# A change to a kernel

A Trainium2 kernel in raw Bass. Each change is traced through the code before it is run; then its result is given, and at the end why.

## The inputs

The reference program's inputs, by name, type and shape:

~~~text
r_dense_output: float32 [2048, 128]
ids: int32 [2048, 26]
tbl_0: float32 [125000, 128]
tbl_1: float32 [1000, 128]
tbl_2: float32 [1250, 128]
tbl_3: float32 [12500, 128]
tbl_4: float32 [1000, 128]
tbl_5: float32 [1250, 128]
tbl_6: float32 [12500, 128]
tbl_7: float32 [1250, 128]
tbl_8: float32 [1250, 128]
tbl_9: float32 [1250, 128]
tbl_10: float32 [1250, 128]
tbl_11: float32 [1250, 128]
tbl_12: float32 [12500, 128]
tbl_13: float32 [12500, 128]
tbl_14: float32 [1000, 128]
tbl_15: float32 [1250, 128]
tbl_16: float32 [1250, 128]
tbl_17: float32 [1250, 128]
tbl_18: float32 [12500, 128]
tbl_19: float32 [1250, 128]
tbl_20: float32 [12500, 128]
tbl_21: float32 [1000, 128]
tbl_22: float32 [1000, 128]
tbl_23: float32 [1250, 128]
tbl_24: float32 [12500, 128]
tbl_25: float32 [12500, 128]
W_top1: float32 [607, 512]
b_top1: float32 [512]
W_top2: float32 [512, 256]
b_top2: float32 [256]
W_top3: float32 [256, 1]
~~~

## The kernel

This version passes the check below.

~~~python
from contextlib import ExitStack
import numpy as np
import concourse.bass as bass
from concourse import mybir
F32 = mybir.dt.float32
F32R = mybir.dt.float32r
I32 = mybir.dt.int32
ALU = mybir.AluOpType
ACT = mybir.ActivationFunctionType
P = 128
BATCH = 2048
D = 128
VOCAB = [125000, 1000, 1250, 12500, 1000, 1250, 12500, 1250, 1250, 1250, 1250, 1250, 12500,
         12500, 1000, 1250, 1250, 1250, 12500, 1250, 12500, 1000, 1000, 1250, 12500, 12500]
TABLES = len(VOCAB)
F = TABLES + 1
H1, H2 = 512, 256
PICKED = sorted(range(TABLES), key=lambda f: VOCAB[f])[:7]
GATHERED = [f for f in range(TABLES) if f not in PICKED]
RP = 125
BLOCKS = [VOCAB[f] // RP for f in PICKED]
MAX_BLOCKS = max(BLOCKS)
ORDER = GATHERED + PICKED
TURNED = 1 + len(GATHERED)
TILE = 128
CHUNK = 256
TILES = CHUNK // TILE
CHUNKS = BATCH // CHUNK
QUAD = 4
QUADS = TURNED // QUAD
GROUP = 4
GF = GROUP * F
GROUPS = TILE // GROUP
UNIT = 4
UNITS = GROUPS // UNIT
GRAM_BANKS = 3
LENT = max(u for u in range(UNITS) if u % GRAM_BANKS == 2)
BANK = 512
NPICK = len(PICKED)
PAIRS_PICKED = -(-NPICK // 2)
STAGED = 4
HOTS = 3
HALF = F // 2
OFFSETS = [(c, 0, F - 1) for c in range(1, HALF + 1)] + [(HALF + 1, 0, HALF)]
PAIRS = sum(n for _, _, n in OFFSETS)
KP = 117
KSTEPS = PAIRS // KP
assert QUADS == 5 and H2 == 2 * P
assert TURNED % QUAD == 0 and GROUPS % UNIT == 0 and UNITS % GRAM_BANKS == 2 and PAIRS_PICKED % 2 == 0
assert PAIRS == KP * KSTEPS and all(VOCAB[f] % RP == 0 for f in PICKED)
def pair_runs():
    out, row = [], 0
    for c, f, n in OFFSETS:
        while n:
            take = min(n, KP - row % KP)
            out.append(((F + 1) * f + c, take, row // KP, row % KP))
            f, n, row = f + take, n - take, row + take
    return out
def pair_rows():
    index = {}
    for r in range(F):
        for s in range(r + 1, F):
            index[(r, s)] = D + len(index)
    feature = [0] + [f + 1 for f in ORDER]
    rows = []
    for q, n, _, _ in pair_runs():
        for j in range(n):
            r, s = divmod(q + (F + 1) * j, F)
            rows.append(index[tuple(sorted((feature[r], feature[s])))])
    return rows
def build(nc, dense, ids, ids_t, tables, w_pairs, w_dense, b1, w2, b2, w3, y_out):
    with ExitStack() as ctx:
        def sb(name, shape, dt=F32):
            return ctx.enter_context(nc.sbuf_tensor(name, shape, dt))
        def psum(name, shape):
            return ctx.enter_context(nc.psum_tensor(name, shape, F32))
        def sem(name):
            return ctx.enter_context(nc.semaphore(name))
        gram_dram = nc.dram_tensor("gram_scratch", (TILES, GROUP, F, F, GROUPS), F32, kind="Internal").ap()
        ident = sb("ident", [P, P])
        ids_sb = [sb(f"ids{t}", [P, TABLES], I32) for t in range(TILES)]
        rows_sb = [sb(f"rows{t}", [P, TURNED, D]) for t in range(TILES)]
        feat_sb = [sb(f"feat{t}", [P, GROUPS, GROUP, F]) for t in range(TILES)]
        gram_sb = [sb(f"gram{t}", [P, GF, GROUPS]) for t in range(TILES)]
        table_sb = [sb(f"table{i}", [RP, 2, BLOCKS[i], D], F32R) for i in range(NPICK)]
        picks_sb = sb("picks", [RP, NPICK, CHUNK], I32)
        row_id = {n: sb(f"row_id{n}", [P, n], I32) for n in sorted(set(BLOCKS))}
        hot_sb = [sb(f"hot{i}", [RP, MAX_BLOCKS, CHUNK], F32R) for i in range(HOTS)]
        pairs_sb = sb("pairs", [KP, KSTEPS, CHUNK])
        dense_sb = sb("dense_t", [P, CHUNK])
        h1_sb = sb("h1", [P, H1 // P, CHUNK])
        h2_sb = sb("h2", [P, H2 // P, CHUNK])
        y_sb = sb("y", [P, BATCH // TILE])
        y_rows = sb("y_rows", [BATCH // TILE, TILE])
        w_pairs_sb = sb("w_pairs_sb", [KP, KSTEPS, H1])
        w_dense_sb = sb("w_dense_sb", [P, 2, H1])
        w_dsum_sb = sb("w_dsum_sb", [P, H1])
        w2_sb = sb("w2_sb", [P, H1 // P, H2])
        w3_sb = sb("w3_sb", [P, H2 // P])
        b1_sb = sb("b1_sb", [P, H1 // P])
        b2_sb = sb("b2_sb", [P, H2 // P])
        turn_ps = [psum(f"turn{i}", [P, QUAD, TILE]) for i in range(2)]
        pick_ps = [psum(f"pickps{i}", [P, 2, CHUNK]) for i in range(2)]
        gram_ps = [psum(f"gramps{i}", [P, BANK]) for i in range(2)] + [pick_ps[0].rearrange("p i n -> p (i n)")]
        top_ps = [psum(f"top{i}", [P, BANK]) for i in range(2)]
        weights_in = sem("weights_in")
        ident_zero = sem("ident_zero")
        ident_ready = sem("ident_ready")
        staged = [sem(f"staged{i}") for i in range(STAGED)]
        split_high = sem("split_high")
        split_low = sem("split_low")
        ids_in = [sem(f"ids_in{t}") for t in range(TILES)]
        picks_in = sem("picks_in")
        dense_in = [sem(f"dense_in{t}") for t in range(TILES)]
        gathered = [[sem(f"gathered{t}_{q}") for q in range(QUADS)] for t in range(TILES)]
        turned = sem("turned")
        feat_act = sem("feat_act")
        feat_dve = sem("feat_dve")
        hot_made = sem("hot_made")
        picked = sem("picked")
        pick_out = sem("pick_out")
        gram_made = sem("gram_made")
        gram_out = sem("gram_out")
        scratch_in = [sem(f"scratch_in{t}") for t in range(TILES)]
        pairs_in = sem("pairs_in")
        pairs_last = sem("pairs_last")
        dense_copied = sem("dense_copied")
        top1_made = sem("top1_made")
        h1_ready = sem("h1_ready")
        top2_made = sem("top2_made")
        h2_ready = sem("h2_ready")
        top3_made = sem("top3_made")
        top_free = sem("top_free")
        y_turned = sem("y_turned")
        y_ready = sem("y_ready")
        y_written = sem("y_written")
        NB1, NB2 = H1 // P, H2 // P
        WEIGHTS = 6
        ACT_QUADS, DVE_QUADS = (QUADS + 1) // 2, QUADS // 2
        runs = pair_runs()
        CALL_A, CALL_B = CHUNKS - 1, CHUNKS
        def columns(call):
            if isinstance(call, int) and call >= CALL_A:
                return slice(TILE * (call - CALL_A), TILE * (call - CALL_A + 1)), TILE
            return slice(0, CHUNK), CHUNK
        def slots_of(q):
            return [f for f in range(QUAD * q, QUAD * q + QUAD) if f > 0]
        def started(c):
            return not isinstance(c, int) or c > 0
        def feat_out(t, q):
            return feat_sb[t][:, :, :, QUAD * q:QUAD * q + QUAD].rearrange("p n s f -> p f s n")
        def feat_in(q):
            return turn_ps[q % 2][:].rearrange("p f (s n) -> p f s n", s=GROUP)
        def last_user(i):
            return max(k for k in range(NPICK) if k % HOTS == i % HOTS)
        def stage(i, n):
            flat = gram_sb[i % STAGED // 2].rearrange("p q n -> p (q n)")
            at = i % 2 * MAX_BLOCKS * D
            return flat[0:RP, at:at + n * D].rearrange("p (j d) -> p j d", d=D)
        block = ctx.enter_context(nc.Block())
        @block.sync
        def _(sp):
            def load_ids(t, c):
                sp.dma_start(ids_sb[t][:], ids[bass.ds(c * CHUNK + t * TILE, TILE), :]).then_inc(ids_in[t], 16)
            def load_dense(t, c):
                sp.dma_start(rows_sb[t][:, 0, :],
                             dense[bass.ds(c * CHUNK + t * TILE, TILE), :]).then_inc(dense_in[t], 16)
            def load_picks(c):
                sp.dma_start(picks_sb[:], ids_t[:, bass.ds(c * CHUNK, CHUNK)].unsqueeze(0)
                             .to_broadcast([RP, NPICK, CHUNK])).then_inc(picks_in, 16)
            def load_table(i):
                sp.dma_start(stage(i, BLOCKS[i]), tables[PICKED[i]].rearrange("(p j) d -> p j d", p=RP)
                             ).then_inc(staged[i % STAGED], 16)
            def next_tile(t, c):
                landed = sp.to_reg(16 * QUAD * c) if started(c - 1) else 16 * QUAD
                landed0 = sp.to_reg(16 * (QUAD - 1) * c) if started(c - 1) else 16 * (QUAD - 1)
                sp.wait_ge(ids_in[t], 16)
                for q in range(1, QUADS):
                    sp.wait_ge(gathered[t][q], landed)
                sp.wait_ge(gathered[t][0], landed0)
                load_ids(t, c)
                freed = QUADS * (TILES * (c - 1) + t) + 1
                if started(c - 1):
                    freed = sp.to_reg(freed)
                sp.wait_ge(dense_in[t], 16)
                sp.wait_ge(turned, freed)
                load_dense(t, c)
            def next_picks(c):
                made = NPICK * c if isinstance(c, int) else sp.to_reg(NPICK * c)
                sp.wait_ge(picks_in, 16)
                sp.wait_ge(hot_made, made)
                load_picks(c)
            def write_gram(t, c):
                sp.wait_ge(gram_out, UNITS * (TILES * c + t + 1))
                for s in range(GROUP):
                    sp.dma_start(gram_dram[t, s].rearrange("f g n -> f (g n)"),
                                 gram_sb[t][F * s:F * s + F, F * s:F * s + F, :]
                                 .rearrange("p g n -> p (g n)")).then_inc(scratch_in[t], 16)
            def read_pairs(c):
                for t in range(TILES):
                    sp.wait_ge(scratch_in[t], 16 * GROUP)
                    sp.wait_ge(scratch_in[t], 16 * GROUP * (c + 1))
                flat = gram_dram.rearrange("t s f g n -> (f g) (t s) n")
                for q, n, k, row in runs:
                    sp.dma_start(pairs_sb[row:row + n, k, :].rearrange("p (u n) -> p u n", n=GROUPS),
                                 flat[q:q + (F + 1) * (n - 1) + 1:F + 1]).then_inc(pairs_in, 16)
            def chunk(c, last):
                read = 16 * len(runs) * c if isinstance(c, int) else sp.to_reg(16 * len(runs) * c)
                write_gram(1, c - 1)
                read_pairs(c - 1)
                if not last:
                    next_tile(0, c + 1)
                    next_picks(c + 1)
                    next_tile(1, c + 1)
                sp.wait_ge(scratch_in[0], 16)
                sp.wait_ge(pairs_in, read)
                write_gram(0, c)
            def read_tile_pairs(t, done):
                sp.wait_ge(top1_made, NB1 * (CHUNKS - 1))
                sp.wait_ge(scratch_in[t], 16 * GROUP * CHUNKS)
                flat = gram_dram[t].rearrange("s f g n -> (f g) s n")
                for q, n, k, row in runs:
                    sp.dma_start(pairs_sb[row:row + n, k, TILE * t:TILE * t + TILE]
                                 .rearrange("p (s n) -> p s n", n=GROUPS),
                                 flat[q:q + (F + 1) * (n - 1) + 1:F + 1]).then_inc(done, 16)
            load_ids(0, 0)
            load_picks(0)
            load_table(0)
            load_table(1)
            load_ids(1, 0)
            load_table(2)
            load_table(3)
            load_dense(0, 0)
            for i in range(STAGED, NPICK):
                sp.wait_ge(split_low, i - STAGED + 1)
                load_table(i)
            load_dense(1, 0)
            sp.dma_start(w_pairs_sb[:], w_pairs.rearrange("(k p) n -> p k n", p=KP)).then_inc(weights_in, 16)
            sp.dma_start(w_dense_sb[:], w_dense.rearrange("(k p) n -> p k n", p=P)).then_inc(weights_in, 16)
            sp.dma_start(w2_sb[:], w2.rearrange("(k p) n -> p k n", p=P)).then_inc(weights_in, 16)
            sp.dma_start(w3_sb[:], w3).then_inc(weights_in, 16)
            sp.dma_start(b1_sb[:], b1).then_inc(weights_in, 16)
            sp.dma_start(b2_sb[:], b2).then_inc(weights_in, 16)
            next_picks(1)
            next_tile(0, 1)
            write_gram(0, 0)
            next_tile(1, 1)
            with sp.Fori(1, CHUNKS - 1) as c:
                chunk(c, False)
            chunk(CHUNKS - 1, True)
            read_tile_pairs(0, pairs_in)
            write_gram(1, CHUNKS - 1)
            read_tile_pairs(1, pairs_last)
            sp.wait_ge(y_ready, 1)
            sp.dma_start(y_out, y_rows[:]).then_inc(y_written, 16)
            sp.wait_ge(y_written, 16)
        @block.gpsimd
        def _(pool):
            def chunk(c):
                for t in range(TILES):
                    pool.wait_ge(ids_in[t], 16 * (c + 1))
                    for q in range(QUADS):
                        if started(c):
                            freed = pool.to_reg(QUADS * (TILES * (c - 1) + t) + q + 1)
                            pool.wait_ge(ids_in[t], 16)
                            pool.wait_ge(turned, freed)
                        for f in slots_of(q):
                            table = ORDER[f - 1]
                            nc.gpsimd.indirect_dma_start(
                                out=rows_sb[t][:, f, :], out_offset=None, in_=tables[table][:, :],
                                in_offset=bass.IndirectOffsetOnAxis(ap=ids_sb[t][:, table:table + 1], axis=0),
                            ).then_inc(gathered[t][q], 16)
            for n in row_id:
                nc.gpsimd.iota(row_id[n][:], pattern=[[1, n]], base=0, channel_multiplier=n).then_inc(ident_ready, 1)
            nc.gpsimd.memset(ident[:], 0.0).then_inc(ident_zero, 1)
            pool.wait_ge(ident_zero, 1)
            nc.gpsimd.affine_select(out=ident[:], in_=ident[:], compare_op=ALU.not_equal, fill=1.0, base=0,
                                    pattern=[[-1, P]], channel_multiplier=1).then_inc(ident_ready, 1)
            chunk(0)
            with pool.Fori(1, CHUNKS) as c:
                chunk(c)
        @block.tensor
        def _(pe):
            def transposes(t, c, q):
                tile = TILES * c + t
                if q == 0:
                    pe.wait_ge(dense_in[t], 16 * (c + 1))
                pe.wait_ge(gathered[t][q], 16 * len(slots_of(q)) * (c + 1))
                before = (ACT_QUADS if q % 2 == 0 else DVE_QUADS) * tile + q // 2
                if not isinstance(before, int) or before > 0:
                    pe.wait_ge(feat_act if q % 2 == 0 else feat_dve, before)
                for j in range(QUAD):
                    last = nc.tensor.transpose(turn_ps[q % 2][:, j, :], rows_sb[t][:, QUAD * q + j, :], ident[:])
                last.then_inc(turned, 1)
            def pick(i, c):
                pe.wait_ge(hot_made, NPICK * c + i + 1)
                if not started(c):
                    pe.wait_ge(split_low, i + 1)
                before = PAIRS_PICKED * c + i // 2 - 1
                if i % 2 == 0 and (started(c) or before > 0):
                    pe.wait_ge(pick_out, before)
                if i == 0 and started(c):
                    pe.wait_ge(gram_out, UNITS * (TILES * c - 1) + LENT + 1)
                for j in range(BLOCKS[i]):
                    for half in range(2):
                        last = nc.tensor.matmul(pick_ps[i // 2 % 2][:, i % 2, :], table_sb[i][:, half, j, :],
                                                hot_sb[i % HOTS][:, j, :], start=(j == 0 and half == 0),
                                                stop=(j == BLOCKS[i] - 1 and half == 1))
                last.then_inc(picked, 1)
            def gram(t, c, u):
                tile = TILES * c + t
                if u == 0:
                    pe.wait_ge(feat_act, ACT_QUADS * (tile + 1))
                    pe.wait_ge(feat_dve, DVE_QUADS * (tile + 1))
                    pe.wait_ge(pick_out, PAIRS_PICKED * (c + 1))
                before = UNITS * tile + (u - GRAM_BANKS + 1 if u >= GRAM_BANKS else u - 1)
                if u >= GRAM_BANKS or (u < 2 and (not isinstance(before, int) or before > 0)):
                    pe.wait_ge(gram_out, before)
                for j in range(UNIT):
                    x = feat_sb[t][:, UNIT * u + j].rearrange("p s f -> p (s f)")
                    last = nc.tensor.matmul(gram_ps[u % GRAM_BANKS][0:GF, GF * j:GF * j + GF], x, x, start=True, stop=True)
                last.then_inc(gram_made, 1)
            def layer1(call, m):
                cols, n = columns(call)
                if m == 0:
                    if isinstance(call, int) and call == CALL_B:
                        pe.wait_ge(pairs_last, 16 * len(runs))
                    else:
                        pe.wait_ge(pairs_in, 16 * len(runs) * (call + 1))
                        pe.wait_ge(dense_copied, TILES * (call + 1))
                    pe.wait_ge(top_free, call + 1)
                if m >= 2:
                    pe.wait_ge(h1_ready, NB1 * call + m - 1)
                ps = top_ps[m % 2][:, 0:n]
                for k in range(KSTEPS):
                    nc.tensor.matmul(ps, w_pairs_sb[:, k, P * m:P * m + P], pairs_sb[:, k, cols],
                                     start=(k == 0), stop=False)
                nc.tensor.matmul(ps, w_dsum_sb[:, P * m:P * m + P], dense_sb[:, cols],
                                 start=False, stop=True).then_inc(top1_made, 1)
            def layer2(call, m):
                cols, n = columns(call)
                ps = top_ps[m % 2][:, 0:n]
                for k in range(NB1):
                    if m == 0:
                        pe.wait_ge(h1_ready, NB1 * call + max(k, 2) + 1)
                    elif k == 0:
                        pe.wait_ge(h1_ready, NB1 * (call + 1))
                    last = nc.tensor.matmul(ps, w2_sb[:, k, P * m:P * m + P], h1_sb[:, k, cols],
                                            start=(k == 0), stop=(k == NB1 - 1))
                last.then_inc(top2_made, 1)
            def layer3(call):
                cols, n = columns(call)
                pe.wait_ge(h2_ready, NB2 * (call + 1))
                for t in range(n // TILE):
                    at = cols.start + TILE * t
                    for k in range(NB2):
                        last = nc.tensor.matmul(top_ps[0][:, t:t + 1], h2_sb[:, k, at:at + TILE],
                                                w3_sb[:, k:k + 1], start=(k == 0), stop=(k == NB2 - 1))
                last.then_inc(top3_made, 1)
            def gram_b_and_picks(c):
                for u in range(UNITS):
                    gram(1, c - 1, u)
                for i in range(NPICK):
                    pick(i, c)
                    if i > 0 and i <= QUADS:
                        transposes(0, c, i - 1)
            pe.wait_ge(ident_ready, 1 + len(row_id))
            for i in range(NPICK):
                pick(i, 0)
            for q in range(QUADS):
                transposes(0, 0, q)
            for u in range(UNITS):
                gram(0, 0, u)
            for q in range(QUADS):
                transposes(1, 0, q)
            pe.wait_ge(weights_in, 16 * WEIGHTS)
            with pe.Fori(1, CHUNKS - 1) as c:
                gram_b_and_picks(c)
                for m in range(NB1):
                    layer1(c - 1, m)
                transposes(1, c, 0)
                layer2(c - 1, 0)
                transposes(1, c, 1)
                layer2(c - 1, 1)
                transposes(1, c, 2)
                transposes(1, c, 3)
                layer3(c - 1)
                transposes(1, c, 4)
                for u in range(UNITS):
                    gram(0, c, u)
            c = CHUNKS - 1
            gram_b_and_picks(c)
            for u in range(UNITS):
                gram(0, c, u)
            for m in range(NB1):
                layer1(c - 1, m)
            for q in range(QUADS):
                transposes(1, c, q)
            for u in range(UNITS):
                gram(1, c, u)
            layer2(c - 1, 0)
            layer2(c - 1, 1)
            layer3(c - 1)
            for call in (CALL_A, CALL_B):
                for m in range(NB1):
                    layer1(call, m)
                layer2(call, 0)
                layer2(call, 1)
                layer3(call)
            pe.wait_ge(top_free, 1 + CHUNKS + 1)
            nc.tensor.transpose(top_ps[1][0:BATCH // TILE, 0:TILE], y_sb[:], ident[:]).then_inc(y_turned, 1)
        @block.scalar
        def _(act):
            def copy_quad(t, c, q):
                tile = TILES * c + t
                if q == 0 and started(c):
                    act.wait_ge(dense_copied, TILES * (c - 1) + t + 1)
                act.wait_ge(turned, QUADS * tile + q + 1)
                nc.scalar.copy(feat_out(t, q), feat_in(q)).then_inc(feat_act, 1)
            def copy_picked(k, c):
                n = min(2, NPICK - 2 * k)
                act.wait_ge(picked, NPICK * c + min(2 * k + 2, NPICK))
                for t in range(TILES):
                    at = TURNED + 2 * k
                    last = nc.scalar.copy(
                        feat_sb[t][:, :, :, at:at + n].rearrange("p n s f -> p f s n"),
                        pick_ps[k % 2][:, 0:n, TILE * t:TILE * t + TILE].rearrange("p f (s n) -> p f s n", s=GROUP))
                last.then_inc(pick_out, 1)
            def copy_gram(t, c, u):
                if u == 0 and started(c):
                    act.wait_ge(scratch_in[t], 16 * GROUP * c)
                if u == 0 and not started(c):
                    act.wait_ge(split_low, NPICK)
                act.wait_ge(gram_made, UNITS * (TILES * c + t) + u + 1)
                nc.scalar.copy(gram_sb[t][0:GF, :, UNIT * u:UNIT * u + UNIT].rearrange("p q n -> p n q"),
                               gram_ps[u % GRAM_BANKS][0:GF, 0:UNIT * GF].rearrange("p (n q) -> p n q", q=GF)
                               ).then_inc(gram_out, 1)
            def layer1(call, m):
                cols, n = columns(call)
                act.wait_ge(top1_made, NB1 * call + m + 1)
                nc.scalar.activation(h1_sb[:, m, cols], top_ps[m % 2][:, 0:n], ACT.Relu,
                                     bias=b1_sb[:, m:m + 1]).then_inc(h1_ready, 1)
            def gram_b_and_picks(c):
                for u in range(UNITS):
                    copy_gram(1, c - 1, u)
                for i in range(NPICK):
                    if i % 2 == 1 or i == NPICK - 1:
                        copy_picked(i // 2, c)
                    if i > 0 and i <= QUADS and i % 2 == 1:
                        copy_quad(0, c, i - 1)
            for i in range(NPICK):
                act.wait_ge(staged[i % STAGED], 16 * (i // STAGED + 1))
                nc.scalar.copy(table_sb[i][:, 0], stage(i, BLOCKS[i])).then_inc(split_high, 1)
            for k in range(PAIRS_PICKED):
                copy_picked(k, 0)
            act.wait_ge(weights_in, 16 * WEIGHTS)
            for q in range(0, QUADS, 2):
                copy_quad(0, 0, q)
            for u in range(UNITS):
                copy_gram(0, 0, u)
            for q in range(0, QUADS, 2):
                copy_quad(1, 0, q)
            with act.Fori(1, CHUNKS - 1) as c:
                gram_b_and_picks(c)
                for m in range(NB1):
                    layer1(c - 1, m)
                for q in range(0, QUADS, 2):
                    copy_quad(1, c, q)
                for u in range(UNITS):
                    copy_gram(0, c, u)
            c = CHUNKS - 1
            gram_b_and_picks(c)
            for u in range(UNITS):
                copy_gram(0, c, u)
            for m in range(NB1):
                layer1(c - 1, m)
            for q in range(0, QUADS, 2):
                copy_quad(1, c, q)
            for u in range(UNITS):
                copy_gram(1, c, u)
            for call in (CALL_A, CALL_B):
                for m in range(NB1):
                    layer1(call, m)
        @block.vector
        def _(dve):
            def one_hot(i, c):
                if i == 0:
                    dve.wait_ge(picks_in, 16 * (c + 1))
                before = NPICK * (c - 1) + last_user(i) + 1 if i < HOTS else NPICK * c + i - HOTS + 1
                if started(c) or i >= HOTS:
                    dve.wait_ge(picked, before)
                for j in range(BLOCKS[i]):
                    last = nc.vector.tensor_scalar(hot_sb[i % HOTS][:, j, :], picks_sb[:, i, :],
                                                   row_id[BLOCKS[i]][0:RP, j:j + 1], None, ALU.is_equal)
                last.then_inc(hot_made, 1)
            def copy_quad(t, c, q):
                dve.wait_ge(turned, QUADS * (TILES * c + t) + q + 1)
                nc.vector.tensor_copy(feat_out(t, q), feat_in(q)).then_inc(feat_dve, 1)
            def dense_copies(c):
                dve.wait_ge(feat_act, ACT_QUADS * (TILES * c + 1) + 1)
                for t in range(TILES):
                    nc.vector.tensor_copy(
                        dense_sb[:, TILE * t:TILE * t + TILE].rearrange("p (s n) -> p s n", s=GROUP),
                        feat_sb[t][:, :, :, 0].rearrange("p n s -> p s n")).then_inc(dense_copied, 1)
            def layer2(call, m):
                cols, n = columns(call)
                dve.wait_ge(top2_made, NB2 * call + m + 1)
                nc.vector.tensor_scalar(h2_sb[:, m, cols], top_ps[m % 2][:, 0:n], b2_sb[:, m:m + 1], 0.0,
                                        ALU.add, ALU.max).then_inc(h2_ready, 1)
            def layer3(call):
                cols, n = columns(call)
                at = (CHUNKS - 1) * TILES + cols.start // TILE if n < CHUNK else call * TILES
                dve.wait_ge(top3_made, call + 1)
                nc.vector.tensor_copy(y_sb[:, bass.ds(at, n // TILE)],
                                      top_ps[0][:, 0:n // TILE]).then_inc(top_free, 1)
            def picks(c):
                for i in range(HOTS, NPICK):
                    one_hot(i, c)
                    if i % 2 == 0:
                        copy_quad(0, c, i - HOTS)
            dve.wait_ge(ident_ready, 1 + len(row_id))
            for i in range(NPICK):
                dve.wait_ge(split_high, i + 1)
                nc.vector.tensor_tensor(table_sb[i][:, 1], stage(i, BLOCKS[i]), table_sb[i][:, 0],
                                        ALU.subtract).then_inc(split_low, 1)
                one_hot(i, 0)
            dve.wait_ge(weights_in, 16 * WEIGHTS)
            nc.vector.tensor_tensor(w_dsum_sb[:], w_dense_sb[:, 0, :], w_dense_sb[:, 1, :],
                                    ALU.add).then_inc(top_free, 1)
            for q in range(1, QUADS, 2):
                copy_quad(0, 0, q)
            for i in range(HOTS):
                one_hot(i, 1)
            for q in range(1, QUADS, 2):
                copy_quad(1, 0, q)
            dense_copies(0)
            with dve.Fori(1, CHUNKS - 1) as c:
                picks(c)
                layer2(c - 1, 0)
                copy_quad(1, c, 1)
                layer2(c - 1, 1)
                copy_quad(1, c, 3)
                layer3(c - 1)
                dense_copies(c)
                for i in range(HOTS):
                    one_hot(i, c + 1)
            c = CHUNKS - 1
            picks(c)
            copy_quad(1, c, 1)
            copy_quad(1, c, 3)
            dense_copies(c)
            for call in (c - 1, CALL_A, CALL_B):
                layer2(call, 0)
                layer2(call, 1)
                layer3(call)
            dve.wait_ge(y_turned, 1)
            nc.vector.tensor_copy(y_rows[:], top_ps[1][0:BATCH // TILE, 0:TILE]).then_inc(y_ready, 1)
def kernel(**inputs):
    import concourse.bacc as bacc
    from concourse.bass_utils import run_bass_kernel_spmd
    def column_blocks(a):
        return np.ascontiguousarray(np.asarray(a).reshape(-1, P).T)
    w1 = np.asarray(inputs["W_top1"])
    ids = np.ascontiguousarray(inputs["ids"])
    arrays = {
        "dense": np.ascontiguousarray(inputs["r_dense_output"]),
        "ids": ids,
        "ids_t": np.ascontiguousarray(ids.T[PICKED]),
        "w_pairs": np.ascontiguousarray(w1[np.array(pair_rows())]),
        "w_dense": np.concatenate([w1[:D], w1[D + PAIRS:]]),
        "b1": column_blocks(inputs["b_top1"]),
        "w2": np.ascontiguousarray(inputs["W_top2"]),
        "b2": column_blocks(inputs["b_top2"]),
        "w3": column_blocks(inputs["W_top3"]),
    }
    for f in range(TABLES):
        arrays[f"tbl_{f}"] = np.ascontiguousarray(inputs[f"tbl_{f}"])
    nc = bacc.Bacc("TRN2", target_bir_lowering=False, num_devices=1)
    ap = {n: nc.dram_tensor(n, a.shape, mybir.dt.from_np(a.dtype), kind="ExternalInput").ap()
          for n, a in arrays.items()}
    y = nc.dram_tensor("y_out", (BATCH // TILE, TILE), F32, kind="ExternalOutput").ap()
    build(nc, ap["dense"], ap["ids"], ap["ids_t"], [ap[f"tbl_{f}"] for f in range(TABLES)], ap["w_pairs"],
          ap["w_dense"], ap["b1"], ap["w2"], ap["b2"], ap["w3"], y)
    result = run_bass_kernel_spmd(nc, [arrays], core_ids=[0])
    return result.results[0]["y_out"].reshape(BATCH, 1)
~~~

## The check

Each version is built for the chip and then run in the instruction-level simulator with its race detector on. The run must end, and the outputs must be finite and agree with the reference within bounds. A version can fail by a data race, a semaphore race, a deadlock, NaN or inf, wrong values, a read of memory that it has not written, or a refusal by the build. The simulator fills memory that was never written with NaN and refuses most reads of bytes that still belong to an earlier tile. The race detector takes semaphore waits and drains, with what follows from them, as order. Queue order serves between TensorE's matmuls and transposes, except in the row-tile case below; on another engine it does not order a compute instruction's write after an earlier compute instruction's read, whatever the distance. It also counts as data races, when nothing orders them, two engines on one PSUM bank and 32-partition quadrant, reads included; two matmuls from different row tiles of one tiling mode into one bank and quadrant; and two Pool instructions in which different Q7 cores both read or both write the same 16 partitions, the cores being counted from each operand's start partition. A wait on an engine's compute instruction covers its earlier compute instructions. Most reads of SBUF or PSUM bytes last written under another tensor's name are refused, padding included.

## Change 1, to the kernel above

~~~diff
--- before.py
+++ after.py
@@ -45,8 +45,9 @@
 PAIRS = sum(n for _, _, n in OFFSETS)
 KP = 117
 KSTEPS = PAIRS // KP
-assert QUADS == 5 and H2 == 2 * P
+assert QUADS == 5 and H2 == 2 * P and UNITS > 2 * KSTEPS
 assert TURNED % QUAD == 0 and GROUPS % UNIT == 0 and UNITS % GRAM_BANKS == 2 and PAIRS_PICKED % 2 == 0
+assert NPICK == STAGED + 3
 assert PAIRS == KP * KSTEPS and all(VOCAB[f] % RP == 0 for f in PICKED)
 def pair_runs():
     out, row = [], 0
@@ -85,15 +86,20 @@
         table_sb = [sb(f"table{i}", [RP, 2, BLOCKS[i], D], F32R) for i in range(NPICK)]
         picks_sb = sb("picks", [RP, NPICK, CHUNK], I32)
         row_id = {n: sb(f"row_id{n}", [P, n], I32) for n in sorted(set(BLOCKS))}
-        hot_sb = [sb(f"hot{i}", [RP, MAX_BLOCKS, CHUNK], F32R) for i in range(HOTS)]
-        pairs_sb = sb("pairs", [KP, KSTEPS, CHUNK])
+        hot_sb = [sb(f"hot{i}", [RP, max(BLOCKS[i::HOTS]), CHUNK], F32R) for i in range(HOTS)]
+        pairs_raw = sb("pairs_raw", [KP, KSTEPS, CHUNK])
+        pairs_sb = sb("pairs", [KP, 2, KSTEPS, CHUNK], F32R)
         dense_sb = sb("dense_t", [P, CHUNK])
         h1_sb = sb("h1", [P, H1 // P, CHUNK])
         h2_sb = sb("h2", [P, H2 // P, CHUNK])
         y_sb = sb("y", [P, BATCH // TILE])
         y_rows = sb("y_rows", [BATCH // TILE, TILE])
-        w_pairs_sb = sb("w_pairs_sb", [KP, KSTEPS, H1])
-        w_dense_sb = sb("w_dense_sb", [P, 2, H1])
+        w_pairs_sb = sb("w_pairs_sb", [KP, 2, KSTEPS, H1], F32R)
+        w_pairs_stage = gram_sb[1].rearrange("p q n -> p (q n)")[
+            0:KP, MAX_BLOCKS * D:MAX_BLOCKS * D + KSTEPS * H1].rearrange("p (k n) -> p k n", k=KSTEPS)
+        w_dense_stage = h1_sb.rearrange("p k n -> p (k n)").rearrange("p (k n) -> p k n", k=2)
+        w_pairs_last = rows_sb[0].rearrange("p f d -> p (f d)")[0:KP, 0:KSTEPS * H1].rearrange(
+            "p (k n) -> p k n", k=KSTEPS)
         w_dsum_sb = sb("w_dsum_sb", [P, H1])
         w2_sb = sb("w2_sb", [P, H1 // P, H2])
         w3_sb = sb("w3_sb", [P, H2 // P])
@@ -124,6 +130,11 @@
         scratch_in = [sem(f"scratch_in{t}") for t in range(TILES)]
         pairs_in = sem("pairs_in")
         pairs_last = sem("pairs_last")
+        pairs_high = sem("pairs_high")
+        pairs_low = sem("pairs_low")
+        w_high = sem("w_high")
+        w_low = sem("w_low")
+        w_last_in = sem("w_last_in")
         dense_copied = sem("dense_copied")
         top1_made = sem("top1_made")
         h1_ready = sem("h1_ready")
@@ -200,27 +211,31 @@
                 for t in range(TILES):
                     sp.wait_ge(scratch_in[t], 16 * GROUP)
                     sp.wait_ge(scratch_in[t], 16 * GROUP * (c + 1))
+                if started(c):
+                    split = KSTEPS * c if isinstance(c, int) else sp.to_reg(KSTEPS * c)
+                    sp.wait_ge(pairs_low, split)
                 flat = gram_dram.rearrange("t s f g n -> (f g) (t s) n")
                 for q, n, k, row in runs:
-                    sp.dma_start(pairs_sb[row:row + n, k, :].rearrange("p (u n) -> p u n", n=GROUPS),
+                    sp.dma_start(pairs_raw[row:row + n, k, :].rearrange("p (u n) -> p u n", n=GROUPS),
                                  flat[q:q + (F + 1) * (n - 1) + 1:F + 1]).then_inc(pairs_in, 16)
             def chunk(c, last):
                 read = 16 * len(runs) * c if isinstance(c, int) else sp.to_reg(16 * len(runs) * c)
-                write_gram(1, c - 1)
-                read_pairs(c - 1)
                 if not last:
                     next_tile(0, c + 1)
                     next_picks(c + 1)
-                    next_tile(1, c + 1)
                 sp.wait_ge(scratch_in[0], 16)
                 sp.wait_ge(pairs_in, read)
                 write_gram(0, c)
+                if not last:
+                    next_tile(1, c + 1)
+                    write_gram(1, c)
+                    read_pairs(c)
             def read_tile_pairs(t, done):
-                sp.wait_ge(top1_made, NB1 * (CHUNKS - 1))
+                sp.wait_ge(pairs_low, KSTEPS * (CHUNKS - 1))
                 sp.wait_ge(scratch_in[t], 16 * GROUP * CHUNKS)
                 flat = gram_dram[t].rearrange("s f g n -> (f g) s n")
                 for q, n, k, row in runs:
-                    sp.dma_start(pairs_sb[row:row + n, k, TILE * t:TILE * t + TILE]
+                    sp.dma_start(pairs_raw[row:row + n, k, TILE * t:TILE * t + TILE]
                                  .rearrange("p (s n) -> p s n", n=GROUPS),
                                  flat[q:q + (F + 1) * (n - 1) + 1:F + 1]).then_inc(done, 16)
             load_ids(0, 0)
@@ -235,8 +250,8 @@
                 sp.wait_ge(split_low, i - STAGED + 1)
                 load_table(i)
             load_dense(1, 0)
-            sp.dma_start(w_pairs_sb[:], w_pairs.rearrange("(k p) n -> p k n", p=KP)).then_inc(weights_in, 16)
-            sp.dma_start(w_dense_sb[:], w_dense.rearrange("(k p) n -> p k n", p=P)).then_inc(weights_in, 16)
+            sp.dma_start(w_pairs_stage, w_pairs.rearrange("(k p) n -> p k n", p=KP)).then_inc(weights_in, 16)
+            sp.dma_start(w_dense_stage, w_dense.rearrange("(k p) n -> p k n", p=P)).then_inc(weights_in, 16)
             sp.dma_start(w2_sb[:], w2.rearrange("(k p) n -> p k n", p=P)).then_inc(weights_in, 16)
             sp.dma_start(w3_sb[:], w3).then_inc(weights_in, 16)
             sp.dma_start(b1_sb[:], b1).then_inc(weights_in, 16)
@@ -245,9 +260,13 @@
             next_tile(0, 1)
             write_gram(0, 0)
             next_tile(1, 1)
+            write_gram(1, 0)
+            read_pairs(0)
             with sp.Fori(1, CHUNKS - 1) as c:
                 chunk(c, False)
             chunk(CHUNKS - 1, True)
+            sp.wait_ge(turned, QUADS * (TILES * (CHUNKS - 1) + 1))
+            sp.dma_start(w_pairs_last, w_pairs.rearrange("(k p) n -> p k n", p=KP)).then_inc(w_last_in, 16)
             read_tile_pairs(0, pairs_in)
             write_gram(1, CHUNKS - 1)
             read_tile_pairs(1, pairs_last)
@@ -322,19 +341,30 @@
                 last.then_inc(gram_made, 1)
             def layer1(call, m):
                 cols, n = columns(call)
+                tail = n < CHUNK
                 if m == 0:
-                    if isinstance(call, int) and call == CALL_B:
+                    if not tail:
+                        pe.wait_ge(pairs_low, KSTEPS * (call + 1))
+                    elif call == CALL_A:
+                        pe.wait_ge(w_last_in, 16)
+                        pe.wait_ge(pairs_in, 16 * len(runs) * CHUNKS)
+                    else:
                         pe.wait_ge(pairs_last, 16 * len(runs))
-                    else:
-                        pe.wait_ge(pairs_in, 16 * len(runs) * (call + 1))
+                    if not tail or call == CALL_A:
                         pe.wait_ge(dense_copied, TILES * (call + 1))
                     pe.wait_ge(top_free, call + 1)
                 if m >= 2:
                     pe.wait_ge(h1_ready, NB1 * call + m - 1)
                 ps = top_ps[m % 2][:, 0:n]
                 for k in range(KSTEPS):
-                    nc.tensor.matmul(ps, w_pairs_sb[:, k, P * m:P * m + P], pairs_sb[:, k, cols],
-                                     start=(k == 0), stop=False)
+                    if tail:
+                        nc.tensor.matmul(ps, w_pairs_last[:, k, P * m:P * m + P], pairs_raw[:, k, cols],
+                                         start=(k == 0), stop=False)
+                        continue
+                    for w_half, x_half in ((0, 0), (0, 1), (1, 0)):
+                        nc.tensor.matmul(ps, w_pairs_sb[:, w_half, k, P * m:P * m + P],
+                                         pairs_sb[:, x_half, k, :],
+                                         start=(k == 0 and w_half == x_half), stop=False)
                 nc.tensor.matmul(ps, w_dsum_sb[:, P * m:P * m + P], dense_sb[:, cols],
                                  start=False, stop=True).then_inc(top1_made, 1)
             def layer2(call, m):
@@ -376,18 +406,18 @@
             pe.wait_ge(weights_in, 16 * WEIGHTS)
             with pe.Fori(1, CHUNKS - 1) as c:
                 gram_b_and_picks(c)
+                transposes(1, c, 0)
+                transposes(1, c, 1)
+                for u in range(UNITS):
+                    gram(0, c, u)
                 for m in range(NB1):
                     layer1(c - 1, m)
-                transposes(1, c, 0)
+                transposes(1, c, 2)
                 layer2(c - 1, 0)
-                transposes(1, c, 1)
                 layer2(c - 1, 1)
-                transposes(1, c, 2)
                 transposes(1, c, 3)
+                transposes(1, c, 4)
                 layer3(c - 1)
-                transposes(1, c, 4)
-                for u in range(UNITS):
-                    gram(0, c, u)
             c = CHUNKS - 1
             gram_b_and_picks(c)
             for u in range(UNITS):
@@ -431,6 +461,8 @@
                     act.wait_ge(scratch_in[t], 16 * GROUP * c)
                 if u == 0 and not started(c):
                     act.wait_ge(split_low, NPICK)
+                    if t == 1:
+                        act.wait_ge(w_low, 1)
                 act.wait_ge(gram_made, UNITS * (TILES * c + t) + u + 1)
                 nc.scalar.copy(gram_sb[t][0:GF, :, UNIT * u:UNIT * u + UNIT].rearrange("p q n -> p n q"),
                                gram_ps[u % GRAM_BANKS][0:GF, 0:UNIT * GF].rearrange("p (n q) -> p n q", q=GF)
@@ -440,6 +472,15 @@
                 act.wait_ge(top1_made, NB1 * call + m + 1)
                 nc.scalar.activation(h1_sb[:, m, cols], top_ps[m % 2][:, 0:n], ACT.Relu,
                                      bias=b1_sb[:, m:m + 1]).then_inc(h1_ready, 1)
+            def split_pairs(c, k):
+                if k == 0:
+                    act.wait_ge(pairs_in, 16 * len(runs) * (c + 1))
+                nc.scalar.copy(pairs_sb[:, 0, k, :], pairs_raw[:, k, :]).then_inc(pairs_high, 1)
+            def gram_a_and_split(c):
+                for u in range(UNITS):
+                    copy_gram(0, c, u)
+                    if u % 2 == 0 and u > 0:
+                        split_pairs(c - 1, u // 2 - 1)
             def gram_b_and_picks(c):
                 for u in range(UNITS):
                     copy_gram(1, c - 1, u)
@@ -454,6 +495,7 @@
             for k in range(PAIRS_PICKED):
                 copy_picked(k, 0)
             act.wait_ge(weights_in, 16 * WEIGHTS)
+            nc.scalar.copy(w_pairs_sb[:, 0], w_pairs_stage).then_inc(w_high, 1)
             for q in range(0, QUADS, 2):
                 copy_quad(0, 0, q)
             for u in range(UNITS):
@@ -462,16 +504,15 @@
                 copy_quad(1, 0, q)
             with act.Fori(1, CHUNKS - 1) as c:
                 gram_b_and_picks(c)
+                copy_quad(1, c, 0)
+                gram_a_and_split(c)
                 for m in range(NB1):
                     layer1(c - 1, m)
-                for q in range(0, QUADS, 2):
-                    copy_quad(1, c, q)
-                for u in range(UNITS):
-                    copy_gram(0, c, u)
+                copy_quad(1, c, 2)
+                copy_quad(1, c, 4)
             c = CHUNKS - 1
             gram_b_and_picks(c)
-            for u in range(UNITS):
-                copy_gram(0, c, u)
+            gram_a_and_split(c)
             for m in range(NB1):
                 layer1(c - 1, m)
             for q in range(0, QUADS, 2):
@@ -513,6 +554,11 @@
                 dve.wait_ge(top3_made, call + 1)
                 nc.vector.tensor_copy(y_sb[:, bass.ds(at, n // TILE)],
                                       top_ps[0][:, 0:n // TILE]).then_inc(top_free, 1)
+            def split_pairs(c):
+                for k in range(KSTEPS):
+                    dve.wait_ge(pairs_high, KSTEPS * c + k + 1)
+                    nc.vector.tensor_tensor(pairs_sb[:, 1, k, :], pairs_raw[:, k, :], pairs_sb[:, 0, k, :],
+                                            ALU.subtract).then_inc(pairs_low, 1)
             def picks(c):
                 for i in range(HOTS, NPICK):
                     one_hot(i, c)
@@ -525,8 +571,11 @@
                                         ALU.subtract).then_inc(split_low, 1)
                 one_hot(i, 0)
             dve.wait_ge(weights_in, 16 * WEIGHTS)
-            nc.vector.tensor_tensor(w_dsum_sb[:], w_dense_sb[:, 0, :], w_dense_sb[:, 1, :],
+            nc.vector.tensor_tensor(w_dsum_sb[:], w_dense_stage[:, 0, :], w_dense_stage[:, 1, :],
                                     ALU.add).then_inc(top_free, 1)
+            dve.wait_ge(w_high, 1)
+            nc.vector.tensor_tensor(w_pairs_sb[:, 1], w_pairs_stage, w_pairs_sb[:, 0],
+                                    ALU.subtract).then_inc(w_low, 1)
             for q in range(1, QUADS, 2):
                 copy_quad(0, 0, q)
             for i in range(HOTS):
@@ -536,8 +585,9 @@
             dense_copies(0)
             with dve.Fori(1, CHUNKS - 1) as c:
                 picks(c)
+                copy_quad(1, c, 1)
+                split_pairs(c - 1)
                 layer2(c - 1, 0)
-                copy_quad(1, c, 1)
                 layer2(c - 1, 1)
                 copy_quad(1, c, 3)
                 layer3(c - 1)
@@ -546,6 +596,7 @@
                     one_hot(i, c + 1)
             c = CHUNKS - 1
             picks(c)
+            split_pairs(c - 1)
             copy_quad(1, c, 1)
             copy_quad(1, c, 3)
             dense_copies(c)
~~~

### Trace

**Step 1. The hunks, in order.**
- Asserts: UNITS > 2*KSTEPS and NPICK == STAGED + 3.
- Buffers: `hot_sb[i]` is sized per slot. New are `pairs_raw` (F32) and `pairs_sb` (two F32R halves). `w_pairs_sb` gets two F32R halves, and `w_dense_sb` is gone.
- Aliases: `w_pairs_stage` in `gram_sb[1]`, `w_dense_stage` in `h1_sb`, `w_pairs_last` in `rows_sb[0]`.
- Semaphores: pairs_high, pairs_low, w_high, w_low, w_last_in.
- SP: `read_pairs` targets `pairs_raw` and waits on pairs_low. `chunk` is reordered, the tail reads wait on pairs_low, weights go to the stages, and a second load of w_pairs is added.
- PE: layer1 uses three F32R products, or F32 in the tail; the loop order changes.
- ACT: wait on w_low, `split_pairs`, weight copy, new loop order.
- DVE: `split_pairs`, weight subtraction, `copy_quad(1, c, 1)` moved.

**Step 2. Constants.** PICKED has five tables of 1000 rows and two of 1250, so BLOCKS = [8,8,8,8,8,10,10] and MAX_BLOCKS = 10. QUADS = 5, UNITS = 8, GF = 108, PAIRS = 351, KSTEPS = 3. The asserts hold: 8 > 6 and 7 == 4 + 3.

**Step 3. Does SBUF still hold it all?** In bytes per partition: ident 512, ids 208, rows 20480, feat 27648, gram 27648, tables 61440, picks 7168, row_id 72, hot (10+8+10)*1024 = 28672, pairs_raw 3072, pairs 6144, dense_t 1024, h1 4096, h2 2048, y 64, y_rows 512, w_pairs 12288, w_dsum 2048, w2 4096, w3/b1/b2 32. The sum is 209272. The Trainium skill's SBUF page gives about 208 KiB usable, 212992 bytes, so about 3720 remain, more than small padding would use.

**Step 4. Hot slots.** Slot 0 serves i = 0, 3, 6 (10 blocks at most), slot 1 serves 1, 4 (8), slot 2 serves 2, 5 (10). `max(BLOCKS[i::HOTS])` gives 10, 8, 10, so every `[:, j, :]` is inside.

**Step 5. Extents of the aliases.** `gram_sb[1]` has 108*32 = 3456 floats per partition. `w_pairs_stage` takes 1280 to 1280 + 1536 = 2816. `w_dense_stage` takes 1024 of 1024 floats of h1. `w_pairs_last` takes 1536 of 2560. All are in bounds.

**Step 6. Who else uses floats 1280..2816 of `gram_sb[1]`?** `stage(i, n)` picks `gram_sb[i % STAGED // 2]` at `i % 2 * MAX_BLOCKS * D`. For i = 3 that is `gram_sb[1]`, offset 1280, length 8*128 = 1024, floats 1280..2304 on partitions 0..124. For i = 2 and 6 it is offset 0, at most 1280 floats, which does not touch. The new load therefore overlaps table 3's stage on partitions 0..116.

**Step 7. Is the load ordered behind the users of table 3's stage?** The users are the DMA `load_table(3)` (staged[3]), the ACT copy into `table_sb[3][:, 0]` (split_high 4) and the DVE subtraction of table 3 (split_low 4). SP's stream before the load is:
- `load_table(3)`, then `load_dense(0, 0)`;
- i = 4 waits split_low >= 1, i = 5 waits >= 2, i = 6 waits `i - STAGED + 1` = 3;
- `load_dense(1, 0)` has no wait;
- `sp.dma_start(w_pairs_stage, ...)`.

The highest value waited for is 3, the completed subtraction of table 2. The subtraction of table 3 raises it to 4, after DVE's `one_hot(2, 0)` and a wait on split_high >= 4. Nothing on SP waits for 4.

**Step 8. Could another chain supply that order?** split_low 3 carries split_high 3, hence ACT's copy of table 2 and staged[2]. ACT's copy of table 3 and its wait on staged[3] come afterwards. Even the arrival of `load_table(3)` is unobserved by SP at that point. The DMA page of the Trainium skill states that two DMAs on one queue are not ordered and that only the completion semaphore orders them. The new DMA is thus unordered against an earlier DMA write, an ACT read and a DVE read of the same bytes. Before the change this load had `w_pairs_sb` to itself and needed no such wait. This is a data race at start-up.

**Step 9. Later users of the weight stage.** ACT's copy waits on weights_in at 96, the subtraction on w_high, and `copy_gram(1, 0, 0)` on w_low >= 1. That side closes. `w_dense_stage` is read before top_free reaches 1, and ACT's first h1 write needs layer1, which waits on top_free.

**Step 10. Does the reordered loop deadlock?** Trip c = 1: SP has already issued write_gram(1, 0) and read_pairs(0); gram_out 16 comes from PE's gram(1, 0) at the start of trip 1, which needs nothing later from SP. SP's `next_tile(1, 2)` waits turned >= 16, which transposes(1, 1, 0) supplies before gram(0, 1). ACT's split_pairs(0) waits for read_pairs(0); pairs_low 3 then frees layer1(0). SP's write_gram(1, 1) waits for gram_out 32, made at the start of trip 2, whose picks and ids were requested before it. A middle trip repeats this. In trip 7, ACT's and DVE's splits of call 6 precede layer1(6). No cycle appears.

**Step 11. Reuse of the pair buffers.** `read_pairs(c)` waits pairs_low >= 3c, so both readers of the previous `pairs_raw` are done. ACT rewrites `pairs_sb` half 0 after its own top1_made waits of the previous call, and half 1 follows through pairs_high. `read_tile_pairs` waits pairs_low 21. These are ordered.

**Step 12. `w_pairs_last` in `rows_sb[0]`.** SP waits turned >= 75, the last transposes of tile 0, themselves behind the gathers. PE waits w_last_in 16. It is ordered and written before it is read.

**Step 13. Operands.** F32R is written by ACT copy and DVE subtract, as for the tables. The three products use F32R on both sides and the closing dense product F32 on both, each into one bank. No illegal operand shows.

**Step 14. Weighing.** The one fault found is the load into `w_pairs_stage` behind split_low >= 3 while table 3's stage needs 4. It lies in straight-line start-up code, on every schedule, and is met before any later stage. Wrong values in table 3 could follow, but the race detector should speak first. The forecast is a data race.

Verdict before the run: it fails with a data race (chance of passing: 4 in 100).

### Result

The version failed with a data race.

~~~text
RaceCondition: Single-core race (core 0)
WRITE(gram1) without proper synchronization with prior op READ(gram1) which is DVE instruction #28, but this WRITE is only synchronized with DVE instructions through #19. The current op is SDMA packets on HWDGE queue of SP (qSPDynamicHW) engines 0,1,2,3,4,5,6,7,8,9,10,11,12 (#12 on engine 0).
Prior Instruction I-2123 : DVE TensorTensor wait:S[split_high]>=4 out=[dt.float32r@table3_set+1024:[[2048, 125], [1, 1024]]] in=[dt.float32@gram1_set+1280:[[3456, 125], [1, 1024]], dt.float32r@table3_set:[[2048, 125], [1, 1024]]] op=AluOpType.subtract  update:S[split_low]++1
Current Instruction I-67 :  SP DMACopy out=[dt.float32@gram1_set+1280:[[3456, 117], [512, 3], [1, 512]]] in=[dt.float32@w_pairs_set:[[512, 117], [59904, 3], [1, 512]]] queue=qSPDynamicHW mode=Copy oob_is_err=True cce_op=AluOpType.bypass single_packet=False ant_dge_precooked=True  update:S[weights_in]+=16
~~~

## Trying a fix

Step 7 found this. The current write is the `w_pairs_stage` load, I-67, at `gram1` float 1280. The prior read is DVE #28, table 3's subtraction waiting `split_high` >= 4. Ordering reaches only DVE #19, because SP waits for `split_low` 3; it needs 4.

~~~diff
--- before.py
+++ after.py
@@ -251,4 +251,5 @@
                 load_table(i)
             load_dense(1, 0)
+            sp.wait_ge(split_low, STAGED)
             sp.dma_start(w_pairs_stage, w_pairs.rearrange("(k p) n -> p k n", p=KP)).then_inc(weights_in, 16)
             sp.dma_start(w_dense_stage, w_dense.rearrange("(k p) n -> p k n", p=P)).then_inc(weights_in, 16)
~~~

`split_low` 4 completes table 3's subtraction and, through `split_high` 4 and `staged[3]`, its copy and load. Reaching it needs nothing later from SP, so no deadlock arises. The `w_low` wait is skipped in the loop, where `started(c - 1)` is true, but `feat_dve` >= 4 before `gram(1, 0, 0)` orders DVE's subtraction ahead of `copy_gram`. An unseen fault in the reordered loops remains the main risk; passing is likely. Chance of passing: 88 in 100.

The patched version passed the check.

The run confirms that the load lacked only the order behind table 3's subtraction; the patched version was not run on a chip. The patch cures the fault and keeps the whole change. It gives up the overlap of all six weight loads with the DVE work from after table 2's subtraction to the end of table 3's. The loads from `w_dense_stage` to `b2_sb` could stand above the wait, since they touch no table stage.

## Why change 1 failed

The rule is the one stated under the check: the race detector takes semaphore waits and drains, with what follows from them, as order. A DMA that overwrites staged bytes therefore has to be ordered, by a wait or a drain or by what follows from them, after every earlier compute access to them. Before the change these lines were protected because the load filled `w_pairs_sb`, which no earlier instruction touched. That a queue does not order two DMAs concerns only the pair with `load_table(3)`. A chip can be harmed too: the weights can land before DVE reads the staged rows, which would spoil table 3's low half.

The trace in hindsight. The forecast of the trace was right. Steps 6, 7 and 8 decided it and hold: the overlap, the highest value of `split_low` that SP waits for, and the absence of another chain.

Step 9 is false in one point: the wait on `w_low` is never emitted. It stands under `not started(c)` with t == 1, but `copy_gram(1, c - 1, u)` is first called inside the Fori, where c - 1 is not an int, so `started` is true. The order comes instead from `feat_dve`: DVE's `copy_quad(1, 0, q)` follows the weight subtraction, PE's `gram(1, 0, 0)` waits for those copies, and ACT waits for `gram_made`. The SBUF sum of 209272 bytes, the waits for `turned` 16 and 75, `gram_out` 16 and 32, and `pairs_low` 21 all recount.

The patched version, which differs from the failing one by a single wait, settles the conclusions of steps 3 and 9 to 13 for the checker, though not the wait that step 9 names: space, the other aliases, the reordered loop, pair-buffer reuse and the F32R operands.

To carry over. When a load is moved from its own buffer into a staging area that earlier work still uses, find the last reader of each overlapping slot and compare the semaphore value it raises with the highest value that the issuing queue has waited for, or look for another chain of waits that covers that reader. A loop that waits only before it reloads a slot covers neither the slots it never reloads nor the last contents of those it does, where their readers come after the highest value it waits for.
